# A change to a kernel

A Trainium2 kernel in Tile. Each change is traced through the code before it is run; then its result is given, and at the end why.

## The inputs

From the reference program:

~~~python
kernel_name = 'mk_macaron_d2_jaxref_r8_38b5b1'
~~~

The reference program's inputs, by name, type and shape:

~~~text
L0_attn_x: float32 [8, 256, 128]
L0_attn_w_q: float32 [128, 128]
L0_attn_w_k: float32 [128, 128]
L0_attn_w_v: float32 [128, 128]
L0_attn_w_o: float32 [128, 128]
L0_ffn_W_in: float32 [128, 128]
L0_ffn_in_norm_w: float32 [128]
L0_ffn_Wr: float32 [8, 128]
L0_ffn_expert_bias: float32 [8]
L0_ffn_Wg: float32 [8, 512, 128]
L0_ffn_Wu: float32 [8, 512, 128]
L0_ffn_Wd: float32 [8, 128, 512]
L0_ffn_enorm_w: float32 [8, 128]
L0_ffn_out_norm_w: float32 [128]
L0_ffn_W_out: float32 [128, 128]
L1_attn_W_uv: float32 [128, 256]
L1_attn_W_o: float32 [128, 128]
L1_attn_rpe_in_w: float32 [1, 32]
L1_attn_rpe_hid_w: float32 [3, 32, 32]
L1_attn_rpe_ln_g: float32 [3, 32]
L1_attn_rpe_ln_b: float32 [3, 32]
L1_attn_rpe_out_w: float32 [32, 128]
L1_attn_decay_gamma: float32 [128]
L1_ffn_W_r: float32 [128, 128]
L1_ffn_W_k: float32 [128, 128]
L1_ffn_W_v: float32 [128, 128]
L1_ffn_mu_r: float32 [128]
L1_ffn_mu_k: float32 [128]
~~~

## The kernel

This version passes the check below. Parts that the changes do not touch are left out, as marked.

~~~python
from contextlib import ExitStack
from functools import partial
import concourse.bass as bass
import concourse.tile as tile
from concourse import mybir
from concourse.bass import ts
from concourse.masks import make_identity
from concourse._compat import with_exitstack
F32 = mybir.dt.float32
AF = mybir.ActivationFunctionType
ALU = mybir.AluOpType
AX = mybir.AxisListType
PSUM = bass.MemoryType.PSUM
P = 128
B, S, D = 8, 256, 128
NCH = 4
TPC = 4
CT = TPC * P
H, HD = 16, 8
E, DFF = 8, 512
NFC = DFF // P
FEAT, LAYERS = 32, 3
RMS_EPS = 1.1920928955078125e-07
# ... lines 24 to 29 stand in the diff
    const = ctx.enter_context(tc.tile_pool(name="const", bufs=1))
    resid = ctx.enter_context(tc.tile_pool(name="resid", bufs=1))
    norm = ctx.enter_context(tc.tile_pool(name="norm", bufs=2))
    small = ctx.enter_context(tc.tile_pool(name="small", bufs=4))
    xntp = ctx.enter_context(tc.tile_pool(name="xntp", bufs=4))
    ps2 = ctx.enter_context(tc.tile_pool(name="ps2", bufs=2, space=PSUM))
    ps1 = ctx.enter_context(tc.tile_pool(name="ps1", bufs=4, space=PSUM))
    def bank(name):
        return ps1.tile([P, 512], F32, tag="ps1", name=name)
    def bank_pair(name):
        return ps2.tile([P, 2, 512], F32, tag="ps2", name=name)
    ident = const.tile([P, P], F32, tag="ident", name="ident")
    make_identity(nc, ident)
    ln_eps = const.tile([P, 1], F32, tag="ln_eps", name="ln_eps")
    nc.gpsimd.memset(ln_eps, LN_EPS)
    rms_eps = const.tile([P, 1], F32, tag="rms_eps", name="rms_eps")
    nc.gpsimd.memset(rms_eps, RMS_EPS)
    x_src = a["x"].rearrange("b (i p) c -> p (b i) c", p=P)
    out_dst = out.rearrange("b (i p) c -> p (b i) c", p=P)
    xs = []
    for c in range(NCH):
        t = resid.tile([P, TPC, D], F32, tag=f"x{c}", name=f"x{c}")
        nc.sync.dma_start(t, x_src[:, ts(c, TPC), :])
        xs.append(t)
    def load(name, shape, src=None, eng=None):
        t = const.tile(shape, F32, tag=name, name=name)
        (eng or nc.sync).dma_start(t, a[name] if src is None else src)
# ... lines 57 to 65 stand in the diff
    before = csm[:, 3:67].rearrange("p (e f) -> p e f", e=E)
    rpe_in = load("rpe_in", [P, FEAT], a["rpe_in"].partition_broadcast(P), eng=nc.gpsimd)
    rpe_g = load("rpe_g", [P, LAYERS, FEAT], a["rpe_g"].partition_broadcast(P), eng=nc.gpsimd)
    rpe_b = load("rpe_b", [P, LAYERS, FEAT], a["rpe_b"].partition_broadcast(P), eng=nc.gpsimd)
# ... lines 70 to 83 stand in the diff
    idft = load("idft", [P, 4, S], a["idft"].rearrange("(q p) m -> p q m", p=P))
    wq_t = load("wq_t", [P, H, HD], a["wq_t"].rearrange("c (h d) -> c h d", h=H))
    wk_t = load("wk_t", [P, H, HD], a["wk_t"].rearrange("c (h d) -> c h d", h=H))
    wv_t = load("wv_t", [P, D])
    wo_t = load("wo_t", [P, D])
    rw_r = load("rw_r", [P, D])
    rw_k = load("rw_k", [P, D])
    rw_v = load("rw_v", [P, D])
    mu_r = load_col("mu_r")
    mu_k = load_col("mu_k")
    w_uv = load("w_uv", [P, 2 * D])
    w_go = load("w_go", [P, D])
    wq_p = const.tile([P, H, 32], F32, tag="wq_p", name="wq_p")
    wk_p = const.tile([P, H, 32], F32, tag="wk_p", name="wk_p")
    for dst, src in ((wq_p, wq_t), (wk_p, wk_t)):
        nc.gpsimd.memset(dst, 0.0)
        nc.gpsimd.tensor_copy(dst[:, :, 0:HD], src)
    om_r = const.tile([P, 1], F32, tag="om_r", name="om_r")
    om_k = const.tile([P, 1], F32, tag="om_k", name="om_k")
    for dst, src in ((om_r, mu_r), (om_k, mu_k)):
        nc.vector.tensor_scalar(dst, src, -1.0, 1.0, ALU.mult, ALU.add)
    def transpose_tiles(src, name):
        pt = bank(name)
        for t in range(TPC):
            nc.tensor.transpose(pt[:, ts(t, P)], src[:, t, :], ident)
        return pt
    def bc_last(ap, n):
        return ap.unsqueeze(len(ap.shape)).to_broadcast([*ap.shape, n])
    def layernorm_t(c, name):
        x = xs[c]
        mean = small.tile([P, TPC], F32, tag="mean", name=f"mean_{name}")
        nc.vector.tensor_reduce(mean, x, AX.X, ALU.add)
        nc.vector.tensor_scalar(mean, mean, 1.0 / D, None, ALU.mult)
        xn = norm.tile([P, TPC, D], F32, tag="xn", name=f"xn_{name}")
        nc.vector.tensor_sub(xn, x, bc_last(mean, D))
        rs = small.tile([P, TPC], F32, tag="lnrs", name=f"lnrs_{name}")
        inv_rms(xn, rs, f"ln_{name}", ln_eps)
        nc.vector.tensor_mul(xn, xn, bc_last(rs, D))
        pt = transpose_tiles(xn, f"pxn_{name}")
        xt = xntp.tile([P, CT], F32, tag="xnt", name=f"xnt_{name}")
        nc.scalar.copy(xt, pt)
        return xt
    def inv_rms(src, dst, name, eps=rms_eps):
        n = src.shape[1]
        sq = norm.tile([P, n, D], F32, tag="sq", name=f"sq_{name}")
        nc.scalar.activation(sq, src, AF.Square)
        nc.vector.tensor_reduce(dst, sq, AX.X, ALU.add)
        nc.scalar.activation(dst, dst, AF.Sqrt, bias=eps, scale=1.0 / D)
        nc.vector.reciprocal(dst, dst)
    def project(xt, w, name):
        pp = bank(name).rearrange("p (t d) -> p t d", t=TPC)
        for t in range(TPC):
            nc.tensor.matmul(pp[:, t, :], xt[:, ts(t, P)], w, start=True, stop=True)
        return pp
    def add_to_x(c, pp, factor):
        nc.vector.scalar_tensor_tensor(xs[c], pp, factor, xs[c], ALU.mult, ALU.add)
    tf = const.tile([P, 4, D], F32, tag="tf", name="tf")
    def position_filter():
        with tc.tile_pool(name="rpe", bufs=2) as rp:
            h = rp.tile([P, 2, FEAT], F32, tag="h", name="rpe_h0")
            for i in range(2):
                nc.scalar.activation(h[:, i, :], rpe_in, AF.Silu, scale=idx_col[:, i : i + 1])
            def transposed(src, name):
                pt = bank(f"prpe_{name}")[0:FEAT, 0:S]
                for i in range(2):
                    nc.tensor.transpose(pt[:, ts(i, P)], src[:, i, :], ident)
                ht = rp.tile([FEAT, S], F32, tag="ht", name=f"rpe_ht_{name}")
                nc.vector.tensor_copy(ht, pt)
                return ht
            for l in range(LAYERS):
                st = rp.tile([P, 2, 6], F32, tag="st", name=f"rpe_st{l}")
                mv = rp.tile([P, 2, 2], F32, tag="mv", name=f"rpe_mv{l}")
                for i in range(2):
                    nc.vector.bn_stats(st[:, i, :], h[:, i, :])
                    nc.vector.bn_aggr(mv[:, i, :], st[:, i, :])
                rs = rp.tile([P, 2], F32, tag="rs", name=f"rpe_rs{l}")
                nc.scalar.activation(rs, mv[:, :, 1], AF.Sqrt, bias=ln_eps)
                nc.vector.reciprocal(rs, rs)
                hn = rp.tile([P, 2, FEAT], F32, tag="hn", name=f"rpe_hn{l}")
                for i in range(2):
                    nc.vector.tensor_scalar(
                        hn[:, i, :], h[:, i, :], mv[:, i, 0:1], rs[:, i : i + 1], ALU.subtract, ALU.mult
                    )
                row = [P, 2, FEAT]
                nc.vector.tensor_mul(hn, hn, rpe_g[:, l : l + 1, :].to_broadcast(row))
                nc.vector.tensor_add(hn, hn, rpe_b[:, l : l + 1, :].to_broadcast(row))
                ht = transposed(hn, f"n{l}")
                ph = bank(f"prh{l}")[:, 0 : 2 * FEAT].rearrange("p (i f) -> p i f", i=2)
                for i in range(2):
                    nc.tensor.matmul(ph[:, i, :], ht[:, ts(i, P)], rpe_hid[:, l, :], start=True, stop=True)
                h = rp.tile([P, 2, FEAT], F32, tag="h", name=f"rpe_h{l + 1}")
                nc.scalar.activation(h, ph, AF.Silu)
            ht = transposed(h, "out")
            pp = bank("prt")[:, 0 : 2 * D].rearrange("p (i d) -> p i d", i=2)
            for i in range(2):
                nc.tensor.matmul(pp[:, i, :], ht[:, ts(i, P)], rpe_out, start=True, stop=True)
            lg = rp.tile([P, D], F32, tag="lg", name="lg")
            nc.scalar.activation(lg, decay, AF.Sigmoid)
            nc.vector.tensor_scalar(lg, lg, 1.0 - GAMMA_LOW, GAMMA_LOW, ALU.mult, ALU.add)
            nc.scalar.activation(lg, lg, AF.Ln)
            dec = rp.tile([P, 2, D], F32, tag="dec", name="dec")
            for i in range(2):
                nc.scalar.activation(dec[:, i, :], lg, AF.Exp, scale=idx_col[:, i : i + 1])
            filt = rp.tile([P, 2, D], F32, tag="filt", name="filt")
            nc.vector.tensor_mul(filt, pp, dec)
            pf = bank("ptf").rearrange("p (q d) -> p q d", q=4)
            for q in range(4):
                for i in range(2):
                    nc.tensor.matmul(
# ... lines 193 to 271 stand in the diff
        nc.vector.tensor_sub(sel, sel, bc_last(mx, E))
        ex = small.tile(sh, F32, tag="ex", name=f"ex_{n}")
        nc.scalar.activation(ex, sel, AF.Exp)
        nc.vector.tensor_mul(ex, ex, mask)
# ... lines 276 to 325 stand in the diff
    def attention():
        with tc.tile_pool(name="at1", bufs=1) as a1, tc.tile_pool(name="at2", bufs=2) as a2:
            scale = HD**-0.5
            vs = [a1.tile([P, TPC, H, 32], F32, tag=f"v{i}", name=f"v{i}") for i in range(2)]
            ms = [a1.tile([P, 2, H, 32], F32, tag=f"m{i}", name=f"m{i}") for i in range(2)]
            for t in vs:
                nc.gpsimd.memset(t, 0.0)
                nc.gpsimd.memset(t[:, :, :, HD : HD + 1], 1.0)
            for t in ms:
                nc.gpsimd.memset(t, 0.0)
            xts = [layernorm_t(c, f"a_{c}") for c in range(NCH)]
            def qkv(c):
                q = a2.tile([P, 4, CT], F32, tag="q", name=f"q_{c}")
                k = a2.tile([P, 4, CT], F32, tag="k", name=f"k_{c}")
                for g in range(4):
                    for w, dst in ((wq_p, q), (wk_p, k)):
                        pp = bank(f"pqk_{c}_{g}")
                        lhs = w[:, ts(g, 4), :].rearrange("p h d -> p (h d)")
                        nc.tensor.matmul(pp, lhs, xts[c], start=True, stop=True)
                        if dst is q:
                            nc.scalar.copy(q[:, g, :], pp)
                        else:
                            nc.vector.tensor_scalar(k[:, g, :], pp, onehot, None, ALU.add)
                pv = project(xts[c], wv_t, f"pv_{c}")
                nc.vector.tensor_copy(
                    vs[c % 2][:, :, :, 0:HD], pv.rearrange("p t (h d) -> p t h d", h=H)
                )
                return q, k
            def row_max(b, g, q, k):
                col = (b % 2) * S
                for jp in range(2):
                    sc = bank_pair(f"pm_{b}_{g}_{jp}").rearrange("p j (i k) -> p j i k", i=2)
                    for i in range(2):
                        for jj in range(2):
                            r = slice(32 * (2 * jp + jj), 32 * (2 * jp + jj) + 32)
                            nc.tensor.matmul(
                                sc[:, jj, i, :],
                                q[r, g, col + i * P : col + (i + 1) * P],
                                k[r, g, col : col + S],
                                start=True,
                                stop=True,
                            )
                    h0 = 4 * g + 2 * jp
                    nc.vector.tensor_reduce(
                        ms[b % 2][:, :, h0 : h0 + 2, HD].rearrange("p i j -> p j i"),
                        sc,
                        AX.X,
                        ALU.max,
                        negate=True,
                    )
            def weigh(b, g, q, k, osb):
                col = (b % 2) * S
                pt = bank(f"pmt_{b}_{g}")[:, 0:S]
                for i in range(2):
                    nc.tensor.transpose(
                        pt[:, ts(i, P)],
                        ms[b % 2][:, i, ts(g, 4), :].rearrange("p h d -> p (h d)"),
                        ident,
                    )
                qa = a2.tile([P, S], F32, tag="qa", name=f"qa_{b}_{g}")
                nc.vector.tensor_add(qa, pt, q[:, g, col : col + S])
                ess = []
                for jp in range(2):
                    sc = bank_pair(f"ps_{b}_{g}_{jp}").rearrange("p j (i k) -> p j i k", i=2)
                    for i in range(2):
                        for jj in range(2):
                            r = slice(32 * (2 * jp + jj), 32 * (2 * jp + jj) + 32)
                            nc.tensor.matmul(
                                sc[:, jj, i, :],
                                k[r, g, col + i * P : col + (i + 1) * P],
                                qa[r, :],
                                start=True,
                                stop=True,
                            )
                    es = a2.tile([P, 2, 2, S], F32, tag="es", name=f"es_{b}_{g}_{jp}", bufs=4)
                    nc.scalar.activation(es, sc, AF.Exp, scale=scale)
                    ess.append(es)
                po = bank(f"po_{b}_{g}")[:, 0:S]
                v = vs[(b // 2) % 2]
# ... lines 405 to 414 left out
            def finish(b, osb):
                cc = a2.tile([P, 2, H, HD], F32, tag="cc", name=f"cc_{b}")
                for i in range(2):
                    pt = bank(f"pot_{b}_{i}")
                    for g in range(4):
                        nc.tensor.transpose(pt[:, ts(g, P)], osb[:, g, ts(i, P)], ident)
                    pt = pt.rearrange("p (h d) -> p h d", h=H)
                    rc = small.tile([P, H], F32, tag="rc", name=f"rc_{b}_{i}")
                    nc.vector.reciprocal(rc, pt[:, :, HD])
                    nc.vector.tensor_mul(cc[:, i], pt[:, :, 0:HD], bc_last(rc, HD))
                pc = bank(f"pcc_{b}")[:, 0:S]
                for i in range(2):
                    nc.tensor.transpose(pc[:, ts(i, P)], cc[:, i].rearrange("p h d -> p (h d)"), ident)
                ct = a2.tile([P, S], F32, tag="ct", name=f"ct_{b}")
                nc.scalar.copy(ct, pc)
                pp = bank(f"pwo_{b}")[:, 0:S].rearrange("p (i d) -> p i d", i=2)
                for i in range(2):
                    nc.tensor.matmul(pp[:, i, :], ct[:, ts(i, P)], wo_t, start=True, stop=True)
                x = xs[b // 2][:, (b % 2) * 2 : (b % 2) * 2 + 2, :]
                nc.vector.tensor_add(x, pp, x)
            pending = None
            done = None
            for b in range(B):
                if b % 2 == 0:
                    q, k = qkv(b // 2)
                osb = a2.tile([P, 4, S], F32, tag="osb", name=f"osb_{b}")
                for g in range(4):
                    row_max(b, g, q, k)
                    if pending is not None:
                        weigh(*pending)
                    if done is not None and g == 1:
                        finish(*done)
                        done = None
                    pending = (b, g, q, k, osb)
                done = (b, osb)
            weigh(*pending)
            finish(*done)
    def channel_mix(f, store=False):
        with tc.tile_pool(name=f"cm{f}", bufs=2) as cp:
            xts = [layernorm_t(c, f"c{f}_{c}") for c in range(NCH)]
            for c in range(NCH):
                n = f"c{f}_{c}"
                xt = xts[c].rearrange("p (b s) -> p b s", b=2)
                mixed = []
                for name, mu, om in (("r", mu_r, om_r), ("k", mu_k, om_k)):
                    xm = cp.tile([P, 2, S], F32, tag=f"x{name}", name=f"x{name}_{n}")
                    nc.gpsimd.tensor_scalar(xm, xt, mu, None, ALU.mult)
                    nc.vector.scalar_tensor_tensor(
                        xm[:, :, 1:S], xt[:, :, 0 : S - 1], om, xm[:, :, 1:S], ALU.mult, ALU.add
                    )
                    mixed.append(xm.rearrange("p b s -> p (b s)"))
                pr = project(mixed[0], rw_r, f"pr_{n}")
                r = cp.tile([P, TPC, D], F32, tag="r", name=f"r_{n}")
                nc.scalar.activation(r, pr, AF.Sigmoid)
                pk = bank(f"pk_{n}")
                nc.tensor.matmul(pk, rw_k, mixed[1], start=True, stop=True)
                ka = cp.tile([P, CT], F32, tag="ka", name=f"ka_{n}")
                nc.scalar.activation(ka, pk, AF.Relu)
                nc.gpsimd.tensor_mul(ka, ka, ka)
                pv = project(ka, rw_v, f"pkv_{n}")
                nc.vector.tensor_mul(r, pv, r)
                add_to_x(c, r, 0.5)
                if store:
                    nc.sync.dma_start(out_dst[:, ts(c, TPC), :], xs[c])
    def gated_conv():
        with tc.tile_pool(name="gc", bufs=2) as gp:
            xts = [layernorm_t(c, f"g_{c}") for c in range(NCH)]
            us, vs = [], []
            for hb in range(2):
                v = gp.tile([P, 2, 4, D], F32, tag="v", name=f"gv_{hb}")
                for cc in range(2):
                    c = 2 * hb + cc
                    pu = bank(f"pgu_{c}")
                    nc.tensor.matmul(pu, w_uv[:, 0:D], xts[c], start=True, stop=True)
                    u = gp.tile([P, CT], F32, tag="u", name=f"gu_{c}", bufs=4)
                    nc.scalar.activation(u, pu, AF.Silu)
                    us.append(u)
                    pv = project(xts[c], w_uv[:, D : 2 * D], f"pgv_{c}")
                    for b in range(2):
                        nc.scalar.activation(v[:, :, 2 * cc + b, :], pv[:, 2 * b : 2 * b + 2, :], AF.Silu)
                vs.append(v)
            for hb in range(2):
                prod = gp.tile([P, 4, 4, D], F32, tag="prod", name=f"prod_{hb}")
                for k in range(2):
                    pf = bank_pair(f"pvf_{hb}_{k}")
                    for part in range(2):
                        for i in range(2):
                            nc.tensor.matmul(
                                pf[:, part, :],
                                dft[:, i, ts(2 * part + k, P)],
                                vs[hb][:, i].rearrange("p b d -> p (b d)"),
                                start=(i == 0),
                                stop=(i == 1),
                            )
                    pf = pf.rearrange("p r (b d) -> p r b d", b=4)
                    sh = [P, 4, D]
                    tr = tf[:, k : k + 1, :].to_broadcast(sh)
                    ti = tf[:, 2 + k : 3 + k, :].to_broadcast(sh)
                    tmp = [gp.tile(sh, F32, tag=f"tmp{i}", name=f"tmp{i}_{hb}_{k}") for i in range(4)]
                    nc.vector.tensor_mul(tmp[0], pf[:, 0], tr)
                    nc.vector.tensor_mul(tmp[1], pf[:, 1], ti)
                    nc.vector.tensor_mul(tmp[2], pf[:, 0], ti)
                    nc.vector.tensor_mul(tmp[3], pf[:, 1], tr)
                    nc.gpsimd.tensor_sub(prod[:, k], tmp[0], tmp[1])
                    nc.gpsimd.tensor_add(prod[:, 2 + k], tmp[2], tmp[3])
                for cc in range(2):
                    c = 2 * hb + cc
                    po = bank(f"pgo_{c}")
                    for b in range(2):
                        for q in range(4):
                            nc.tensor.matmul(
                                po[:, ts(b, S)],
                                prod[:, q, 2 * cc + b, :],
                                idft[:, q, :],
                                start=(q == 0),
                                stop=(q == 3),
                            )
                    uo = gp.tile([P, CT], F32, tag="uo", name=f"uo_{c}")
                    nc.vector.tensor_mul(uo, po, us[c])
                    pp = project(uo, w_go, f"pgw_{c}")
                    nc.vector.tensor_add(xs[c], pp, xs[c])
    moe_ffn(0, between=position_filter)
    attention()
    moe_ffn(1)
    channel_mix(0)
    gated_conv()
    channel_mix(1, store=True)
def _constants():
    import numpy as np
    t = np.arange(S)[:, None]
    angle = np.pi * ((2 * np.arange(S)[None, :] + 1) * t % 1024) / 512.0
    dft = np.concatenate([np.cos(angle), -np.sin(angle)], axis=1)
    small = np.zeros((P, 67), np.float32)
    small[:, 0] = np.arange(P)
    small[:, 1] = np.arange(P) + P
# ... lines 550 to 556 stand in the diff
    }
def kernel(**inputs):
    import numpy as np
    import concourse.bacc as bacc
    from concourse.bass_utils import run_bass_kernel_spmd
    i = {k: np.asarray(v) for k, v in inputs.items()}
    wd = i["L0_ffn_Wd"].reshape(E, D, NFC, P)
    laid = {
        "x": i["L0_attn_x"],
        "wq_t": i["L0_attn_w_q"].T,
        "wk_t": i["L0_attn_w_k"].T,
# ... lines 568 to 580 stand in the diff
        "w_go": i["L1_attn_W_o"],
        "rpe_in": i["L1_attn_rpe_in_w"].reshape(FEAT),
        "rpe_hid": i["L1_attn_rpe_hid_w"],
        "rpe_g": i["L1_attn_rpe_ln_g"],
        "rpe_b": i["L1_attn_rpe_ln_b"],
        "rpe_out": i["L1_attn_rpe_out_w"],
        "decay": i["L1_attn_decay_gamma"],
        "rw_r": i["L1_ffn_W_r"].T,
        "rw_k": i["L1_ffn_W_k"].T,
        "rw_v": i["L1_ffn_W_v"].T,
        "mu_r": i["L1_ffn_mu_r"],
        "mu_k": i["L1_ffn_mu_k"],
        **_constants(),
    }
    nc = bacc.Bacc("TRN2", target_bir_lowering=False, num_devices=1)
    arrays, args = {}, {}
    for name, v in laid.items():
        v = np.ascontiguousarray(v)
        arrays[f"in_{name}_dram"] = v
        dt = mybir.dt.from_np(v.dtype)
        args[name] = nc.dram_tensor(f"in_{name}_dram", v.shape, dt, kind="ExternalInput").ap()
    out = nc.dram_tensor("out_0_dram", (B, S, D), F32, kind="ExternalOutput").ap()
    with tile.TileContext(nc) as tc:
        macaron_kernel(tc, args, out)
    r = run_bass_kernel_spmd(nc, [arrays], core_ids=[0])
    return r.results[0]["out_0_dram"]
~~~

## The check

Each version is built for the chip and then run in the instruction-level simulator with its race detector on. The run must end, and the outputs must be finite and agree with the reference within bounds. A version can fail by a data race, a semaphore race, a deadlock, NaN or inf, wrong values, a read of memory that it has not written, or a refusal by the build. The simulator fills memory that was never written with NaN and refuses most reads of bytes that still belong to an earlier tile. Tile gives a tile its slot at its first write; tiles of one tag take their slots in the order in which the code first writes them, while other ready work may be reordered; a deadlock over slots is found when the kernel is built.

## Change 1, to the kernel above

~~~diff
--- before.py
+++ after.py
@@ -24,6 +24,15 @@
 LN_EPS = 1e-05
 GAMMA_LOW = 0.99
 BIG = 1e30
+I32 = mybir.dt.int32
+NTOK = B * S
+ROW = 132
+TT = 256
+NT = (2 * NTOK + E * (TT - 1)) // TT
+REGION = NTOK
+HS_ROWS = (E + 1) * REGION + NT * TT
+FAR = 1 << 20
+WALL = 3 * DFF + D
 @with_exitstack
 def macaron_kernel(ctx: ExitStack, tc: tile.TileContext, a: dict, out: bass.AP):
     nc = tc.nc
@@ -57,9 +66,17 @@
         return t
     def load_col(name):
         return load(name, [P, 1], a[name].rearrange("(p o) -> p o", o=1))
-    win_t = load("win_t", [P, D])
+    win_r = const.tile([P, D + E], F32, tag="win_r", name="win_r")
+    nc.sync.dma_start(win_r[:, 0:D], a["win_t"])
+    win = load("win", [P, D])
     inw = load_col("inw")
     wr_t = load("wr_t", [P, E])
+    tri = load("tri", [P, P])
+    ones = const.tile([P, P], F32, tag="ones", name="ones")
+    nc.gpsimd.memset(ones, 1.0)
+    tokid = const.tile([P, NCH * TPC, 2, ROW - D], I32, tag="tokid", name="tokid")
+    nc.sync.dma_start(tokid, a["tokid"])
+    tabc = load("tabc", [P, 2 * E * E + 2 * NT * E + NT + 2 + E])
     eb = load("eb", [P, E], a["eb"].partition_broadcast(P))
     csm = load("csm", [P, 67])
     idx_col, onehot = csm[:, 0:2], csm[:, 2:3]
@@ -70,14 +87,6 @@
     rpe_hid = load("rpe_hid", [FEAT, LAYERS, FEAT], a["rpe_hid"].rearrange("l i o -> i l o"), eng=nc.gpsimd)
     rpe_out = load("rpe_out", [FEAT, D], eng=nc.gpsimd)
     decay = load("decay", [P, D], a["decay"].partition_broadcast(P), eng=nc.gpsimd)
-    wg_t = const.tile([P, E, DFF], F32, tag="wg_t", name="wg_t")
-    wu_t = const.tile([P, E, DFF], F32, tag="wu_t", name="wu_t")
-    wd_t = const.tile([P, E, NFC, D], F32, tag="wd_t", name="wd_t")
-    for e in range(0, E, 2):
-        nc.sync.dma_start(wg_t[:, e : e + 2, :], a["wg_t"][:, e : e + 2, :])
-        nc.gpsimd.dma_start(wu_t[:, e : e + 2, :], a["wu_t"][:, e : e + 2, :])
-        nc.gpsimd.dma_start(wd_t[:, e : e + 2], a["wd_t"][:, e : e + 2])
-    enw = load("enw", [P, E, D], a["enw"].partition_broadcast(P))
     onw = load_col("onw")
     wout_t = load("wout_t", [P, D])
     dft = load("dft", [P, 2, 512], a["dft"].rearrange("(i p) f -> p i f", p=P))
@@ -193,79 +202,107 @@
                         pf[:, q, :], dft[:, i, ts(q, P)], filt[:, i, :], start=(i == 0), stop=(i == 1)
                     )
             nc.vector.tensor_copy(tf, pf)
+    wrn = const.tile([P, E], F32, tag="wrn", name="wrn")
+    nc.vector.tensor_scalar(wrn, wr_t, inw, None, ALU.mult)
+    pwr = bank("pwr")[:, 0:E]
+    nc.tensor.matmul(pwr, win, wrn, start=True, stop=True)
+    nc.vector.tensor_copy(win_r[:, D : D + E], pwr)
+    thr = tabc[:, 0 : E * E].rearrange("p (e j) -> p e j", e=E)
+    upto = tabc[:, E * E : 2 * E * E].rearrange("p (e f) -> p e f", e=E)
+    o = 2 * E * E
+    tof = tabc[:, o : o + NT * E].rearrange("p (t e) -> p t e", t=NT)
+    eof = tabc[:, o + NT * E : o + 2 * NT * E].rearrange("p (t e) -> p t e", t=NT)
+    o += 2 * NT * E
+    tid = tabc[:, o : o + NT]
+    slot = tabc[:, o + NT : o + NT + 2]
+    base = tabc[:, o + NT + 2 : o + NT + 2 + E]
     def moe_ffn(f, between=None):
-        with tc.tile_pool(name=f"moe{f}", bufs=2) as mp, tc.tile_pool(name=f"moeh{f}", bufs=4) as hp:
-            hts, gates = [], []
-            for c in range(NCH):
-                n = f"f{f}_{c}"
-                xt = layernorm_t(c, n)
-                pp = project(xt, win_t, f"pin_{n}")
-                rs = small.tile([P, TPC], F32, tag="rs", name=f"rs_{n}")
-                inv_rms(pp, rs, f"in_{n}")
-                hn = norm.tile([P, TPC, D], F32, tag="hn", name=f"hn_{n}")
-                nc.vector.tensor_mul(hn, pp, bc_last(rs, D))
-                pt = transpose_tiles(hn, f"phn_{n}")
-                ht = hp.tile([P, CT], F32, tag="ht", name=f"ht_{n}")
-                nc.vector.tensor_scalar(ht, pt, inw, None, ALU.mult)
-                hts.append(ht)
-            for c in range(NCH):
-                gates.append(route(hts[c], hp, f"f{f}_{c}"))
+        hs = tc.dram_tile([HS_ROWS, ROW], F32, name=f"hs{f}")
+        y2 = tc.dram_tile([2 * NTOK, ROW], F32, name=f"y2{f}")
+        with tc.tile_pool(name=f"moe{f}", bufs=3) as mp, tc.tile_pool(name=f"moeh{f}", bufs=4) as hp:
+            macc = hp.tile([P, NCH * TPC + 1, E], F32, tag="macc", name=f"macc_{f}", bufs=1)
+            nc.vector.memset(macc[:, 0, :], 0.0)
+            gates = [dispatch(f, c, hp, macc, hs) for c in range(NCH)]
+            tab, valid = table(f, hp, macc[:, NCH * TPC, :])
             if between is not None:
                 between()
-            ys = [None] * NCH
-            sss = [None] * NCH
-            todo = {}
             pending = None
+            for t in range(NT):
+                w, hst, hg = gate_up(f, t, tab, hs, mp)
+                if pending is not None:
+                    down(*pending)
+                pending = (f, t, w, hst, hg, valid, y2, mp)
+            down(*pending)
             for c in range(NCH):
-                ys[c] = mp.tile([P, E, TPC, D], F32, tag="y", name=f"y_f{f}_{c}")
-                sss[c] = small.tile([P, E, TPC], F32, tag="ss", name=f"ss_f{f}_{c}")
-                for e in range(E):
-                    hg = gate_up(hts[c], e, mp, f"f{f}_{c}_{e}")
-                    if pending is not None:
-                        down(*pending)
-                    pending = (hg, e, ys[c], sss[c], f"f{f}_{c}_{e}")
-                    for fn in todo.pop((c, e), ()):
-                        fn()
-                n = f"f{f}_{c}"
-                st = {"acc": mp.tile([P, TPC, D], F32, tag="acc", name=f"acc_{n}")}
-                def first(c=c, st=st, n=n):
-                    st["cf"] = coefficients(sss[c], gates[c], n)
-                def step(e, c=c, st=st):
-                    accumulate(e, ys[c], st["cf"], st["acc"])
-                def last(c=c, st=st, n=n):
-                    moe_out(c, st["acc"], n)
-                todo[(c + 1, 0)] = [first, partial(step, 0), partial(step, 1)]
-                for e in range(2, E):
-                    todo[(c + 1, e - 1)] = [partial(step, e)]
-                todo[(c + 1, E - 1)] = [last]
-            down(*pending)
-            for fns in todo.values():
-                for fn in fns:
-                    fn()
-    def route(ht, hp, n):
+                moe_out(f, c, gates[c], y2, hp)
+    def dispatch(f, c, hp, macc, hs):
+        n = f"f{f}_{c}"
+        xt = layernorm_t(c, n)
+        pair = bank_pair(f"pin_{n}")
+        pp = pair[:, :, 0 : 2 * (D + E)].rearrange("p i (j d) -> p i j d", j=2)
+        for t in range(TPC):
+            nc.tensor.matmul(pp[:, t // 2, t % 2, :], xt[:, ts(t, P)], win_r, start=True, stop=True)
+        rs = small.tile([P, TPC], F32, tag="rs", name=f"rs_{n}")
+        sq = norm.tile([P, TPC, D], F32, tag="sq", name=f"sqin_{n}")
+        sq4 = sq.rearrange("p (i j) d -> p i j d", i=2)
+        nc.scalar.activation(sq4, pp[:, :, :, 0:D], AF.Square)
+        nc.vector.tensor_reduce(rs, sq, AX.X, ALU.add)
+        nc.scalar.activation(rs, rs, AF.Sqrt, bias=rms_eps, scale=1.0 / D)
+        nc.vector.reciprocal(rs, rs)
+        rs2 = rs.rearrange("p (i j) -> p i j", i=2)
+        lg = small.tile([P, TPC, E], F32, tag="lg", name=f"lg_{n}")
+        nc.vector.tensor_mul(lg.rearrange("p (i j) e -> p i j e", i=2), pp[:, :, :, D : D + E], bc_last(rs2, E))
+        hrow = hp.tile([P, TPC, 2, ROW], F32, tag="hrow", name=f"hrow_{n}", bufs=2)
+        ha = hrow[:, :, 0, 0:D]
+        nc.vector.tensor_mul(ha.rearrange("p (i j) d -> p i j d", i=2), pp[:, :, :, 0:D], bc_last(rs2, D))
+        nc.vector.tensor_copy(hrow[:, :, 1, 0:D], ha)
+        nc.vector.tensor_copy(hrow[:, :, :, D:ROW].bitcast(I32), tokid[:, ts(c, TPC)])
         sh = [P, TPC, E]
         sh4 = [P, TPC, E, E]
-        pl = bank(f"plog_{n}")[:, 0 : TPC * E].rearrange("p (t e) -> p t e", t=TPC)
-        for t in range(TPC):
-            nc.tensor.matmul(pl[:, t, :], ht[:, ts(t, P)], wr_t, start=True, stop=True)
         lb = small.tile(sh, F32, tag="lb", name=f"lb_{n}")
-        nc.vector.tensor_add(lb, pl, eb.unsqueeze(1).to_broadcast(sh))
+        nc.vector.tensor_add(lb, lg, eb.unsqueeze(1).to_broadcast(sh))
         other = lb.unsqueeze(2).to_broadcast(sh4)
         own = lb.unsqueeze(3).to_broadcast(sh4)
         gt = small.tile(sh4, F32, tag="gt", name=f"gt_{n}", bufs=2)
         eq = small.tile(sh4, F32, tag="eq", name=f"eq_{n}", bufs=2)
         nc.vector.tensor_tensor(gt, other, own, ALU.is_gt)
         nc.vector.tensor_tensor(eq, other, own, ALU.is_equal)
-        nc.gpsimd.tensor_mul(eq, eq, before.unsqueeze(1).to_broadcast(sh4))
-        nc.gpsimd.tensor_add(gt, gt, eq)
+        nc.vector.tensor_mul(eq, eq, before.unsqueeze(1).to_broadcast(sh4))
+        nc.vector.tensor_add(gt, gt, eq)
         rank = small.tile(sh, F32, tag="rank", name=f"rank_{n}")
         nc.vector.tensor_reduce(rank, gt, AX.X, ALU.add)
         mask = small.tile(sh, F32, tag="mask", name=f"mask_{n}")
         nc.vector.tensor_scalar(mask, rank, 2.0, None, ALU.is_lt)
+        for t in range(TPC):
+            i = c * TPC + t
+            nc.vector.tensor_add(macc[:, i + 1, :], macc[:, i, :], mask[:, t, :])
+        pr = bank(f"prank_{n}")[:, 0 : TPC * E]
+        nc.tensor.matmul(pr, ones, macc[:, ts(c, TPC), :].rearrange("p t e -> p (t e)"), start=True, stop=False)
+        nc.tensor.matmul(pr, tri, mask.rearrange("p t e -> p (t e)"), start=False, stop=True)
+        at = small.tile(sh, F32, tag="at_row", name=f"at_row_{n}")
+        nc.vector.tensor_add(at, pr.rearrange("p (t e) -> p t e", t=TPC), base.unsqueeze(1).to_broadcast(sh))
+        nc.vector.tensor_mul(at, at, mask)
+        pos = small.tile([P, TPC, 2], F32, tag="pos", name=f"pos_{n}")
+        both = small.tile([P, TPC], F32, tag="both", name=f"both_{n}")
+        nc.vector.tensor_reduce(pos[:, :, 0], at, AX.X, ALU.max)
+        nc.vector.tensor_reduce(both, at, AX.X, ALU.add)
+        nc.vector.tensor_sub(pos[:, :, 1], both, pos[:, :, 0])
+        posi = hp.tile([P, TPC, 2], I32, tag="posi", name=f"posi_{n}")
+        nc.vector.tensor_copy(posi, pos)
+        for t in range(TPC):
+            for k in range(2):
+                ins = nc.gpsimd.indirect_dma_start(
+                    out=hs,
+                    out_offset=bass.IndirectOffsetOnAxis(ap=posi[:, t, k : k + 1], axis=0),
+                    in_=hrow[:, t, k, :],
+                    in_offset=None,
+                )
+                tc.declare_no_dep(ins.ins, group=f"hs{f}", reason="rows of their own")
+                tc.add_to_no_dep_group(f"hs{f}", ins.ins)
         off = small.tile(sh, F32, tag="off", name=f"off_{n}")
         nc.vector.tensor_scalar(off, mask, 1.0, BIG, ALU.subtract, ALU.mult)
         sel = small.tile(sh, F32, tag="sel", name=f"sel_{n}")
-        nc.vector.tensor_mul(sel, pl, mask)
+        nc.vector.tensor_mul(sel, lg, mask)
         nc.vector.tensor_add(sel, sel, off)
         mx = small.tile([P, TPC], F32, tag="mx", name=f"mx_{n}")
         nc.vector.tensor_reduce(mx, sel, AX.X, ALU.max)
@@ -276,50 +313,130 @@
         sm = small.tile([P, TPC], F32, tag="sm", name=f"sm_{n}")
         nc.vector.tensor_reduce(sm, ex, AX.X, ALU.add)
         nc.vector.reciprocal(sm, sm)
-        g = hp.tile(sh, F32, tag="gates", name=f"gates_{n}")
-        nc.vector.tensor_mul(g, ex, bc_last(sm, E))
+        first = small.tile(sh, F32, tag="first", name=f"first_{n}")
+        nc.vector.tensor_tensor(first, at, bc_last(pos[:, :, 0], E), ALU.is_equal)
+        nc.vector.tensor_mul(first, first, ex)
+        g = hp.tile([P, TPC, 2], F32, tag="gates", name=f"gates_{n}")
+        nc.vector.tensor_reduce(g[:, :, 0], first, AX.X, ALU.add)
+        nc.vector.tensor_sub(ex, ex, first)
+        nc.vector.tensor_reduce(g[:, :, 1], ex, AX.X, ALU.add)
+        nc.vector.tensor_mul(g, g, bc_last(sm, 2))
         return g
-    def gate_up(ht, e, mp, n):
-        hg = mp.tile([P, NFC, CT], F32, tag="hg", name=f"hg_{n}")
-        for k in range(0, NFC, 2):
-            pg = bank_pair(f"pg_{n}_{k}")
-            pu = bank_pair(f"pu_{n}_{k}")
-            for w, p in ((wg_t, pg), (wu_t, pu)):
-                for i in range(2):
-                    nc.tensor.matmul(p[:, i, :], w[:, e, ts(k + i, P)], ht, start=True, stop=True)
-            sg = mp.tile([P, 2, CT], F32, tag="sg", name=f"sg_{n}_{k}")
-            nc.scalar.activation(sg, pg, AF.Silu)
-            nc.vector.tensor_mul(hg[:, k : k + 2, :], pu, sg)
-        return hg
-    def down(hg, e, y, ss, n):
-        py = bank(f"py_{n}").rearrange("p (t d) -> p t d", t=TPC)
-        for t in range(TPC):
+    def table(f, hp, mtot):
+        def t_(shape, name, dt=F32):
+            return hp.tile(shape, dt, tag=f"tab_{name}", name=f"tab_{name}_{f}", bufs=1)
+        pc = bank(f"pcnt_{f}")[:, 0:E]
+        nc.tensor.matmul(pc, ones, mtot, start=True, stop=True)
+        cnt = t_([P, E], "cnt")
+        nc.vector.tensor_copy(cnt, pc)
+        over = t_([P, E, E], "over")
+        nc.vector.tensor_tensor(over, bc_last(cnt, E), thr, ALU.is_gt)
+        nt = t_([P, E], "nt")
+        nc.vector.tensor_reduce(nt, over, AX.X, ALU.add)
+        nc.vector.tensor_mul(over, nt.unsqueeze(1).to_broadcast([P, E, E]), upto)
+        cum = t_([P, E], "cum")
+        nc.vector.tensor_reduce(cum, over, AX.X, ALU.add)
+        sh = [P, NT, E]
+        le = t_(sh, "le")
+        nc.vector.tensor_tensor(le, cum.unsqueeze(1).to_broadcast(sh), tof, ALU.is_le)
+        et = t_([P, NT], "et")
+        nc.vector.tensor_reduce(et, le, AX.X, ALU.add)
+        nc.vector.tensor_mul(le, le, nt.unsqueeze(1).to_broadcast(sh))
+        j = t_([P, NT], "j")
+        nc.vector.tensor_reduce(j, le, AX.X, ALU.add)
+        nc.vector.tensor_sub(j, tid, j)
+        nc.vector.tensor_scalar(j, j, float(TT), None, ALU.mult)
+        tab = t_([P, 2, NT], "tab", I32)
+        row = t_([P, NT], "row")
+        nc.vector.scalar_tensor_tensor(row, et, float(REGION), j, ALU.mult, ALU.add)
+        nc.vector.tensor_scalar(tab[:, 0, :], row, 1.0, None, ALU.add)
+        nc.vector.tensor_scalar(tab[:, 1, :], et, float(E - 1), None, ALU.min)
+        nc.vector.tensor_tensor(le, bc_last(et, E), eof, ALU.is_equal)
+        nc.vector.tensor_mul(le, le, cnt.unsqueeze(1).to_broadcast(sh))
+        left = t_([P, NT], "left")
+        nc.vector.tensor_reduce(left, le, AX.X, ALU.add)
+        nc.vector.tensor_sub(left, left, j)
+        valid = t_([P, NT, 2], "valid", I32)
+        nc.vector.tensor_tensor(valid, bc_last(left, 2), slot.unsqueeze(1).to_broadcast([P, NT, 2]), ALU.is_gt)
+        return tab, valid
+    def gate_up(f, t, tab, hs, mp):
+        n = f"f{f}_{t}"
+        SP = mybir.EngineType.SP
+        row = nc.values_load(tab[0:1, 0, t : t + 1], engines=[SP], min_val=1, max_val=HS_ROWS - TT)
+        e = nc.values_load(tab[0:1, 1, t : t + 1], engines=[SP], min_val=0, max_val=E - 1)
+        hst = mp.tile([P, 2, ROW], F32, tag="hst", name=f"hst_{n}")
+        nc.sync.dma_start(hst, hs[bass.ds(row, TT), :].rearrange("(s p) c -> p s c", p=P))
+        w = mp.tile([P, WALL], F32, tag="w", name=f"w_{n}")
+        nc.sync.dma_start(w, a["wall"][bass.ds(e, 1), :, :].rearrange("o p f -> p (o f)"))
+        pt = bank(f"pht_{n}")[:, 0:TT]
+        for s in range(2):
+            nc.tensor.transpose(pt[:, ts(s, P)], hst[:, s, 0:D], ident)
+        ht = mp.tile([P, TT], F32, tag="ht", name=f"ht_{n}")
+        nc.vector.tensor_scalar(ht, pt, inw, None, ALU.mult)
+        pg = bank_pair(f"pg_{n}").rearrange("p i (k t) -> p (i k) t", k=2)
+        pu = bank_pair(f"pu_{n}").rearrange("p i (k t) -> p (i k) t", k=2)
+        for o, p in ((0, pg), (DFF, pu)):
+            for k in range(NFC):
+                nc.tensor.matmul(p[:, k, :], w[:, o + k * P : o + k * P + P], ht, start=True, stop=True)
+        hg = mp.tile([P, NFC, TT], F32, tag="hg", name=f"hg_{n}", bufs=2)
+        sg = mp.tile([P, NFC, TT], F32, tag="sg", name=f"sg_{n}", bufs=2)
+        nc.scalar.activation(sg, pg, AF.Silu)
+        nc.vector.tensor_mul(hg, pu, sg)
+        return w, hst, hg
+    def down(f, t, w, hst, hg, valid, y2, mp):
+        n = f"f{f}_{t}"
+        py = bank(f"py_{n}")[:, 0 : 2 * D].rearrange("p (s d) -> p s d", s=2)
+        for s in range(2):
             for k in range(NFC):
                 nc.tensor.matmul(
-                    py[:, t, :], hg[:, k, ts(t, P)], wd_t[:, e, k, :], start=(k == 0), stop=(k == NFC - 1)
+                    py[:, s, :],
+                    hg[:, k, ts(s, P)],
+                    w[:, 2 * DFF + k * D : 2 * DFF + k * D + D],
+                    start=(k == 0),
+                    stop=(k == NFC - 1),
                 )
-        sq = norm.tile([P, TPC, D], F32, tag="ysq", name=f"ysq_{n}")
-        nc.scalar.activation(sq, py, AF.Square)
-        nc.vector.tensor_copy(y[:, e], py)
-        nc.vector.tensor_reduce(ss[:, e, :], sq, AX.X, ALU.add)
-    def coefficients(ss, g, n):
-        cf = small.tile([P, E, TPC], F32, tag="cf", name=f"cf_{n}")
-        nc.scalar.activation(cf, ss, AF.Sqrt, bias=rms_eps, scale=1.0 / D)
+        yrow = mp.tile([P, 2, ROW], F32, tag="yrow", name=f"yrow_{n}")
+        nc.gpsimd.memset(yrow[:, :, D + 1 : ROW], 0.0)
+        sq = mp.tile([P, 2, D], F32, tag="ysq", name=f"ysq_{n}", bufs=2)
+        for s in range(2):
+            nc.scalar.activation(sq[:, s], py[:, s], AF.Square, accum_out=yrow[:, s, D : D + 1])
+        nc.vector.tensor_mul(
+            yrow[:, :, 0:D], py, w[:, 3 * DFF : WALL].unsqueeze(1).to_broadcast([P, 2, D])
+        )
+        idx = mp.tile([P, 2], I32, tag="idx", name=f"idx_{n}")
+        nc.gpsimd.memset(idx, FAR)
+        nc.vector.copy_predicated(idx, valid[:, t, :], hst[:, :, D].bitcast(I32))
+        for s in range(2):
+            ins = nc.gpsimd.indirect_dma_start(
+                out=y2,
+                out_offset=bass.IndirectOffsetOnAxis(ap=idx[:, s : s + 1], axis=0),
+                in_=yrow[:, s, :],
+                in_offset=None,
+                bounds_check=2 * NTOK - 1,
+                oob_is_err=False,
+            )
+            tc.declare_no_dep(ins.ins, group=f"y2{f}", reason="rows of their own")
+            tc.add_to_no_dep_group(f"y2{f}", ins.ins)
+    def moe_out(f, c, g, y2, hp):
+        n = f"f{f}_{c}"
+        y = hp.tile([P, 2, TPC, ROW], F32, tag="y", name=f"y_{n}", bufs=2)
+        for k in range(2):
+            r = k * NTOK + c * CT
+            nc.sync.dma_start(y[:, k], y2[r : r + CT, :].rearrange("(t p) c -> p t c", p=P))
+        cf = small.tile([P, 2, TPC], F32, tag="cf", name=f"cf_{n}")
+        nc.scalar.activation(cf, y[:, :, :, D], AF.Sqrt, bias=rms_eps, scale=1.0 / D)
         nc.vector.reciprocal(cf, cf)
-        nc.vector.tensor_mul(cf, cf, g.rearrange("p t e -> p e t"))
-        return cf
-    def accumulate(e, y, cf, acc):
-        dst = acc if e == 0 else y[:, e]
-        nc.vector.tensor_mul(y[:, e], y[:, e], bc_last(cf[:, e, :], D))
-        nc.gpsimd.tensor_mul(dst, y[:, e], enw[:, e : e + 1, :].to_broadcast([P, TPC, D]))
-        if e > 0:
-            nc.vector.tensor_add(acc, acc, dst)
-    def moe_out(c, acc, n):
+        nc.vector.tensor_mul(cf, cf, g.rearrange("p t k -> p k t"))
+        acc = norm.tile([P, TPC, D], F32, tag="acc", name=f"acc_{n}")
+        for t in range(TPC):
+            nc.vector.tensor_scalar(acc[:, t], y[:, 0, t, 0:D], cf[:, 0, t : t + 1], None, ALU.mult)
+            nc.vector.scalar_tensor_tensor(
+                acc[:, t], y[:, 1, t, 0:D], cf[:, 1, t : t + 1], acc[:, t], ALU.mult, ALU.add
+            )
         rs = small.tile([P, TPC], F32, tag="rs", name=f"ors_{n}")
         inv_rms(acc, rs, f"out_{n}")
-        an = norm.tile([P, TPC, D], F32, tag="hn", name=f"an_{n}")
-        nc.vector.tensor_mul(an, acc, bc_last(rs, D))
-        pt = transpose_tiles(an, f"pan_{n}")
+        nc.vector.tensor_mul(acc, acc, bc_last(rs, D))
+        pt = transpose_tiles(acc, f"pan_{n}")
         at = norm.tile([P, CT], F32, tag="at", name=f"at_{n}")
         nc.vector.tensor_scalar(at, pt, onw, None, ALU.mult)
         add_to_x(c, project(at, wout_t, f"pout_{n}"), 0.5)
@@ -550,7 +667,28 @@
     small[HD::32, 2] = 1.0
     e = np.arange(E)
     small[:, 3:] = (e[None, :] < e[:, None]).astype(np.float32).reshape(-1)
+    p = np.arange(P)
+    tok = np.arange(NCH * TPC)[None, :, None] * P + p[:, None, None]
+    tokid = np.concatenate([tok, tok + NTOK], axis=2)[..., None]
+    tokid = np.tile(tokid, (1, 1, 1, ROW - D)).astype(np.int32)
+    t = np.arange(NT)
+    row = np.concatenate(
+        [
+            np.tile(TT * np.arange(E), E),
+            (e[None, :] <= e[:, None]).reshape(-1),
+            np.repeat(t, E),
+            np.tile(e, NT),
+            t,
+            [0, P],
+            REGION * e + 1,
+        ]
+    ).astype(np.float32)
+    tabc = np.tile(row, (P, 1))
+    tabc[:, -E - 2 : -E] += p[:, None]
     return {
+        "tri": (p[:, None] < p[None, :]).astype(np.float32),
+        "tokid": tokid,
+        "tabc": tabc,
         "dft": dft.astype(np.float32),
         "idft": np.ascontiguousarray(dft.T / S).astype(np.float32),
         "csm": small,
@@ -568,13 +706,19 @@
         "wv_t": i["L0_attn_w_v"].T,
         "wo_t": i["L0_attn_w_o"].T,
         "win_t": i["L0_ffn_W_in"].T,
+        "win": i["L0_ffn_W_in"],
         "inw": i["L0_ffn_in_norm_w"],
         "wr_t": i["L0_ffn_Wr"].T,
         "eb": i["L0_ffn_expert_bias"],
-        "wg_t": i["L0_ffn_Wg"].transpose(2, 0, 1),
-        "wu_t": i["L0_ffn_Wu"].transpose(2, 0, 1),
-        "wd_t": wd.transpose(3, 0, 2, 1),
-        "enw": i["L0_ffn_enorm_w"],
+        "wall": np.concatenate(
+            [
+                i["L0_ffn_Wg"].transpose(0, 2, 1),
+                i["L0_ffn_Wu"].transpose(0, 2, 1),
+                wd.transpose(0, 3, 2, 1).reshape(E, P, DFF),
+                np.broadcast_to(i["L0_ffn_enorm_w"][:, None, :], (E, P, D)),
+            ],
+            axis=2,
+        ),
         "onw": i["L0_ffn_out_norm_w"],
         "wout_t": i["L0_ffn_W_out"].T,
         "w_uv": i["L1_attn_W_uv"],
~~~

### Trace

**Step 1. The diff in order.**
- Constants: `NT = (4096 + 8*255)//256 = 23`, `HS_ROWS = 9*2048 + 23*256 = 24320`, `ROW = 132`, `WALL = 1664`.
- Loads: `win_r` [128,136], `win`, `tri`, `ones`, `tokid` (int32) and `tabc` come in. Resident `wg_t`, `wu_t`, `wd_t` and `enw` go.
- `wrn`/`pwr`: the router is folded into `win_r[:, 128:136]`. Views of `tabc` are taken.
- `moe_ffn`: DRAM tiles `hs`, `y2`, carrier `macc`, 23 dynamic tiles.
- `dispatch`: projection in a bank pair, ranks in bank `prank`, scatter to `hs`.
- `table`: counts, per-tile expert and row.
- `gate_up`, `down`: register-addressed loads, scatter to `y2`.
- `moe_out`: reads `y2`, combines two rows per token.
- Host: `tri`, `tokid`, `tabc`, `win`, `wall`.

**Step 2. `tabc` layout.** Lengths are 64, 64, 184, 184, 23, 2 and 8, summing to 529. The load asks 128+368+23+2+8 = 529. The slice `-E - 2 : -E` is columns 519 and 520, which are `[0, P]`; adding p gives slots p and 128+p. The views start at 0, 64, 128, 312, 496, 519 and 521, so they agree.

**Step 3. Folded router.** `matmul(pwr, win, wrn)` gives, for input i, the sum over outputs of W_in[out,i]·inw[out]·Wr[e,out]. Multiplying by the token's `rs` gives the old logits, since `rs` is per token. Only rounding differs; a near tie for second place could swap an expert for a token. That is possible but not shown. `win_r` has both halves written before its matmul, by the DMA and by `tensor_copy`.

**Step 4. PSUM in `dispatch`.** Each bank of the pair has 2·136 = 272 columns, under 512, and the two groups there each finish in one matmul. `prank` opens with `start=True` over 32 columns and adds `tri` with `start=False` over the same 32, with no group between in that bank. The bits set by the first matmul make the second accumulate, as the Trainium skill's PSUM page states. Peak PSUM is 2·2 + 4 = 8 banks.

**Step 5. Ranks by hand.** `macc[:,0]` is zero and `macc[:, i+1] = macc[:, i] + mask`. For c=0 the matmul reads entries 0..3, for c=1 4..7, for c=3 12..15; entry 16 goes to `table`. `ones` sums all partitions of earlier tiles; `tri[p,m] = p<m` adds earlier tokens of this tile. Thus expert e gets rows 2048e+1 upward, each once. Masked-out entries become 0, and `pos` is the maximum and the other. Exactly two experts have rank below 2, ties being split by `before`. All sums stay below 2^24, so they are exact in fp32.

**Step 6. Can scatters collide?** The rows differ by Step 5, and `declare_no_dep` covers only members of `hs{f}`. The later `nc.sync.dma_start(hst, hs[...])` is not in the group, so its dependency on the writes stands by the printed code. How the helpers carry all 32 writes is builder behaviour not printed; no fault is visible. Each f has its own DRAM tiles.

**Step 7. The tile table.** Take counts of 512 each: `thr` values 0 and 256 are below 512, so `nt` = 2 and `cum` = 2,4,...,16. At t=0, `et`=0, j=0, row 1. At t=9, `cum[0..3]` ≤ 9, `et`=4, j=9−8=1, row 4·2048+256+1. At t=22, `et`=8, j=6, row 16384+1536+1 = 17921, within `24064`. Expert index is clamped to 7. For `et`=8 no `eof` matches, so `left` = −j·256 and nothing is valid. At most 23 tiles are needed: sum of ceilings ≤ floor(6136/256) = 23. One expert with 2048 tokens needs eight tiles, ending at local row 2048, inside its region.

**Step 8. Are unwritten `hs` rows read?** Yes: 23·256 = 5888 rows are read, 4096 written. At t=22 above every row is unwritten, so `hst` receives NaN in the simulator. The question is where it goes. In `transpose`, a token is a partition that becomes a column. The Trainium skill describes TensorE transposition as a mode, distinct from an ordinary product; if values pass through, the NaN stays in its column. `gate_up` then treats tokens as moving columns, `down` as output partitions, and `accum_out` is per partition. No reduction crosses tokens.

**Step 9. Can such a row reach `y2`?** `idx` is `FAR` except where `valid`; `copy_predicated` takes the id only there. `FAR` = 1048576 exceeds 4095, and `oob_is_err=False` drops it. So every NaN row is discarded. A partly filled tile depends on the transpose moving data without mixing zeros times NaN. This remains the main exposure: a checker that objects to any NaN carried by an instruction would stop here. The printed code holds nothing that fills those rows.

**Step 10. Ids and `y2` coverage.** `tokid` holds tile·128+p and that plus 2048, repeated in four columns, so all of `hrow` is written. The bit patterns pass by DMA unchanged. `hst[:, :, D].bitcast(I32)` reads one. Every token contributes k=0 and k=1, so all 4096 rows of `y2` are written. `moe_out` reads rows k·2048+512c in `(t p)` order, matching the ids. `yrow` columns 0..127, 128 and 129..131 are all written.

**Step 11. Weights and norm.** `wall` per expert is Wg^T 512, Wu^T 512, Wd as [P, (k d)] 512, enorm 128. `gate_up` reads offsets 0 and 512; `down` reads 1024+128k; the last 128 scale `py`. The square sum is taken before the enorm factor, as earlier. Gates: `first` selects the expert whose row equals `pos[0]`; the remainder is k=1. Same formula as before.

**Step 12. Slots.** `w` and `hst` have three buffers; two are live across a `gate_up`/`down` pair. `hg` has two: hg(t+1) is written before down(t), while hg(t+2) follows down(t). Both bank pairs are released by Silu and the multiply; `py` uses `ps1`. `gates` and `posi` have four for four chunks. No cycle appears. Space shrinks: 52 KiB of constants leave, and `w` adds 19.5 KiB.

**Step 13. Operand legality.** GpSimd touches only SBUF and DRAM here. Each VectorE instruction has at most one PSUM input. Integer outputs come from comparisons, copies and exact small values; reductions write fp32. Moving `before` work to VectorE keeps SBUF operands. Table entries are int32 before `values_load`, with ranges that Step 7 respects.

**Step 14. Weighing.** No certain index, slot or ordering fault was found. The riskiest access is the `hst` load of unwritten `hs` rows; `nc.vector.copy_predicated(idx, valid[:, t, :], ...)` with the bounds check keeps them out of `y2`. If that load or the NaN passing through is itself rejected, the failure would be G or E. The forecast is a pass, with that doubt kept.

Verdict before the run: it passes the check (chance of passing: 62 in 100).

### Result

The version produced NaN or inf.

~~~text
NonfiniteError: hs0_173 has 27324 nan elements, 80.859375%
~~~

## Trying a fix

Steps 8 and 9 found it. The total is 27324/0.80859375 = 33792 = 256·132, one `hst` load from `hs0`; 27324/132 = 207 rows were never written, 49 were. The repair tried is to write finite values to `hs` before the scatters; nothing after the load acts early enough.

~~~diff
--- before.py
+++ after.py
@@ -75,4 +75,6 @@
     ones = const.tile([P, P], F32, tag="ones", name="ones")
     nc.gpsimd.memset(ones, 1.0)
+    blank = const.tile([P, REGION // P, ROW], F32, tag="blank", name="blank")
+    nc.gpsimd.memset(blank, 0.0)
     tokid = const.tile([P, NCH * TPC, 2, ROW - D], I32, tag="tokid", name="tokid")
     nc.sync.dma_start(tokid, a["tokid"])
@@ -219,4 +221,7 @@
     def moe_ffn(f, between=None):
         hs = tc.dram_tile([HS_ROWS, ROW], F32, name=f"hs{f}")
+        for r in range(0, HS_ROWS, REGION):
+            m = min(REGION, HS_ROWS - r)
+            nc.sync.dma_start(hs[r : r + m, :].rearrange("(p k) c -> p k c", p=P), blank[:, 0 : m // P, :])
         y2 = tc.dram_tile([2 * NTOK, ROW], F32, name=f"y2{f}")
         with tc.tile_pool(name=f"moe{f}", bufs=3) as mp, tc.tile_pool(name=f"moeh{f}", bufs=4) as hp:
~~~

Eleven fills of 2048 rows and one of 1792 cover all 24320, so every dynamic load finds finite data, and `valid` still discards blank rows. The fills are outside the no-dependency group, so the scatters should wait for them; how that group carries an earlier write is the main risk. `blank` adds 16·132·4 = 8448 bytes per partition, less than the removed weights freed. A wrong route or value hidden by the stop could still show. Chance of passing: 77 in 100.

The patched version passed the check.

The run confirms that filling `hs` before the scatters removes the NaN and that the routed result agrees in the simulator; the patched version was not run on a chip. It cures the unwritten read. It gives up scatters free to start before the 12 fills of each call. The fill is wider than the reads: the highest window ends at row 18176, so `HS_ROWS` could shrink to `(E + 1) * REGION`.

## Why change 1 failed

The deciding rule comes from the check: never-written memory is NaN, and a DMA load of float32 rows from it fails. Before the change no DRAM row buffer existed: each expert took the whole `hts[c]` from SBUF, fully written. Harm on a chip is unclear (not run): `FAR` and `bounds_check` discard those rows, but the Trainium skill's TensorE page writes transpose as `out = in.T @ identity`, a product in which a NaN could meet its neighbours' zeros.

The trace in hindsight. Step 8 found the place: "5888 rows are read, 4096 written" and "`hst` receives NaN in the simulator". It then asked whether the NaN could reach the result, and Step 9 answered with `copy_predicated` and the bounds check, leaving a checker that objects to any NaN as the main exposure. It was assumed that discarding the rows later satisfies the check. The check's stated rules list a read of memory that the version has not written as a failure of its own. The load itself meets that, before any `valid` is applied.

Step 14 named this load and "G or E", yet ranked it as a doubt. It was certain: the windows hold more rows than the scatters write, whatever the routing. Steps 2, 7 and 12 recount correctly, and the patched version leaves the table and the masks as they were.

To carry over. When a change reads fixed-size windows from a buffer filled by a data-dependent scatter, compare rows read with rows written. Under this check an unwritten row fails at the load, even if later masks discard it.
